# A change to a kernel

A Trainium2 kernel in raw Bass. Each change is traced through the code before it is run; then its result is given, and at the end why.

## The inputs

From the reference program:

~~~python
kernel_name = 'mk_adj_resnorm_d2_adj_r2_2f5a1f'
_drawn_inputs = setup_inputs
def setup_inputs(seed: int=0):
    np.random.seed(seed)
    _w = jnp.asarray
    def _rec_inputs():
        import jax
        import jax.numpy as jnp
        _gk = jax.random.key(seed)
        x = -9.806e-05 + 1 * jax.random.normal(jax.random.fold_in(_gk, 1), (4096, 64), jnp.float32)
        _a = jax.random.bernoulli(jax.random.fold_in(_gk, 2), 0.000488281, (4096, 4096))
        _a = jnp.logical_or(_a, jnp.swapaxes(_a, -1, -2))
        _a = jnp.logical_or(_a, jnp.eye(4096, dtype=bool))
        adj = _a.astype(jnp.int32)
        return (x, adj)
    x, adj = _rec_inputs()
    def _L0_gnn_setup():
        import jax, jax.numpy as jnp
        import numpy as np
        N = 4096
        D = 64
        NEG_INF = -9000000000000000.0
        LEAKY_SLOPE = 0.01
        key = jax.random.key(seed)
        k1, k2, k3 = jax.random.split(key, 3)
        h = jax.random.normal(k1, (N, D), dtype=jnp.float32)
        adj = jax.random.randint(k2, (N, N), 0, 2, dtype=jnp.int32)
        bound = float(np.sqrt(6.0 / (2 * D + 1)))
        a = jax.random.uniform(k3, (2 * D, 1), dtype=jnp.float32, minval=-bound, maxval=bound)
        return {'h': h, 'adj': adj, 'a': a}
    _L0_gnn_all = _L0_gnn_setup()
    _L0_gnn_in = {k: v for k, v in _L0_gnn_all.items() if k in ('a',)}
    del _L0_gnn_all
    def _L1_gnn_setup():
        import jax, jax.numpy as jnp
        import numpy as np
        ALPHA = 0.2
        NEG_INF = -9000000000000000.0
        key = jax.random.key(seed)
        k1, k2, k3, k4 = jax.random.split(key, 4)
        N, F_IN, F_OUT = (512, 64, 64)
        h = jax.random.normal(k1, (N, F_IN), dtype=jnp.float32)
        adj = jax.random.randint(k2, (N, N), 0, 2, dtype=jnp.int32)
        lim_W = 1.414 * np.sqrt(6.0 / (F_IN + F_OUT))
        W = jax.random.uniform(k3, (F_IN, F_OUT), minval=-lim_W, maxval=lim_W, dtype=jnp.float32)
        lim_a = 1.414 * np.sqrt(6.0 / (2 * F_OUT + 1))
        a = jax.random.uniform(k4, (2 * F_OUT, 1), minval=-lim_a, maxval=lim_a, dtype=jnp.float32)
        return {'h': h, 'adj': adj, 'W': W, 'a': a}
    _L1_gnn_all = _L1_gnn_setup()
    _L1_gnn_in = {k: v for k, v in _L1_gnn_all.items() if k in ('W', 'a')}
    del _L1_gnn_all
    return {'x': x, 'adj': adj, 'L0_gnn_a': _L0_gnn_in['a'], 'L1_gnn_W': _L1_gnn_in['W'], 'L1_gnn_a': _L1_gnn_in['a']}
def setup_inputs(seed=0):
    import zlib
    import numpy as np
    out = dict(_drawn_inputs(seed))
    spreads = {}
    factors = {}
    for name, (base, spread) in spreads.items():
        noise = np.random.default_rng([zlib.crc32(name.encode()), seed]).standard_normal(out[name].shape)
        drawn = base * np.exp(spread * noise) if base else spread * noise
        out[name] = jnp.asarray(drawn.astype(out[name].dtype))
    for name, factor in factors.items():
        out[name] = (out[name] * factor).astype(out[name].dtype)
    return out
~~~

## The kernel

This version passes the check below. Parts that the changes do not touch are left out, as marked.

~~~python
from contextlib import ExitStack
import concourse.bass as bass
from concourse import mybir
P = 128
N = 4096
F = 64
NQ = 8
TI = 4
KB = 8
NB = 4
ROWS = TI * P
KP = 2
NU = KB // KP
UW = KP * P
FD = F + 1
PD = F + 2
SPLIT = 3
WC = SPLIT * FD
SR = 8
MR = 4
SLOPE = (0.01, 0.2)
# ... lines 22 to 31 left out
LEAD = 2
LOOKS = (3, 5, 6)
LATE_LOOKS = (2, 4, 5, 6, 3)
# ... lines 35 to 41 stand in the diff
AX = mybir.AxisListType
F32 = mybir.dt.float32
BF16 = mybir.dt.bfloat16
# ... lines 45 to 51 left out
def fast_attention(nc, x, adj, a0, w1, a1, x1_dram, out, flag, stored):
    with ExitStack() as ctx:
        def sb(name, shape, dt):
            return ctx.enter_context(nc.sbuf_tensor(name, shape, dt))
        def ps(name, shape, dt):
            return ctx.enter_context(nc.psum_tensor(name, shape, dt))
        def sem(name):
            return ctx.enter_context(nc.semaphore(name))
        mask_t = sb("mask_t", [P, NQ, NU, TI * P], U32)
# ... lines 61 to 67 left out
        val = sb("val", [P, KB * NB, FD], F32)
        split = sb("split", [P, 2, NB, 2, 2, FD], F32)
        x_chunks = sb("x_chunks", [P, NQ * TI, F], F32)
# ... lines 71 to 74 left out
        ident = sb("ident", [P, P], F32)
        ones = sb("ones", [P, 1], F32)
        share = sb("share", [P, 1], F32)
        att1 = sb("att1", [F, 2], F32)
        proj = sb("proj", [P, 2, PD], F32)
# ... lines 80 to 85 stand in the diff
        acol = sb("acol", [P, 2, 2, NQ, TI], F32)
        stat = sb("stat", [P, 2], F32)
        gst = sb("gst", [2, 4], F32)
# ... lines 89 to 93 left out
        lone = sb("lone", [P, TI], F32)
        small = sb("small", [P, 6, TI], F32)
        bst = sb("bst", [P, TI, 6], F32)
# ... lines 97 to 103 stand in the diff
        wt = xout[0:F, :, :].rearrange("p t d -> p (t d)")[:, 0:P]
        acc = [ps(f"acc{t}", [P, 512], F32) for t in range(TI)]
        tb = ps("tb", [P, TI, P], F32)
        pg = ps("pg", [P, 512], F32)
        srcb = ps("srcb", [P, 2, 512], F32)
# ... lines 109 to 114 stand in the diff
        ones_set = sem("ones_set")
        ident_zero = sem("ident_zero")
        ident_set = sem("ident_set")
        ones_col = sem("ones_col")
        proj_zero = sem("proj_zero")
        wt_turned = sem("wt_turned")
        wt_copied = sem("wt_copied")
# ... lines 122 to 128 stand in the diff
        d_set = sem("d_set")
        looked = sem("looked")
        packed = sem("packed")
# ... lines 132 to 144 left out
        dcen_set = sem("dcen_set")
        b_set = sem("b_set")
# ... lines 147 to 179 left out
        out_end = sem("out_end")
        adj_v = adj.rearrange("(q p t) (u j) -> q u p t j", t=TI, p=P, u=NU)
# ... lines 182 to 188 stand in the diff
            return wmov[:, layer].rearrange("p (g b) c -> p g b c", b=NB)[:, i]
        def top_of(i):
            return parts_of(i).rearrange("p b s r c -> p (b s r c)").bitcast(BF16)\
                .rearrange("p (b s r c h) -> p b s r c h", b=NB, s=2, r=2, h=2)[:, :, :, :, :, 1]
# ... lines 193 to 195 left out
        mask_pairs = mask_t[:, :, :, :].rearrange("p q u i -> p (q u) i")
# ... lines 197 to 215 left out
        def is_first(q):
            return isinstance(q, int) and q == 0
        def is_second(q):
            return isinstance(q, int) and q == 1
# ... lines 220 to 240 left out
        def pair_ahead(layer, q, k):
            if layer == 1 or k % KP or is_last(q) and k == KB - KP or is_first(q) and k < KB - KP:
                return None
            return next_pair(q, k // KP)
        def mask_at(block):
# ... lines 246 to 257 stand in the diff
            return layer, q - 1, NQ * layer + q - 1
        def multiply(eng, ops, layer, i):
            n = NQ * layer + i
            g = i
            cs = slice(NB * g, NB * g + NB)
# ... lines 263 to 266 left out
            eng.wait_ge(b_set, b_lots(layer, g))
# ... lines 268 to 270 left out
            ops.tensor_tensor(parts_of(i)[:, :, :, 0, :], val[:, cs, :].unsqueeze(2).broadcast_to([P, NB, 2, FD]),
                              bcol[:, :, cs].rearrange("p s b -> p b s").unsqueeze(3).broadcast_to([P, NB, 2, FD]),
                              ALU.mult).then_inc(w_prod, 1)
        def epilogue_sums(eng, ops, layer, q, Q):
# ... lines 275 to 287 left out
            ops.tensor_tensor(num, num, tmp, ALU.add).then_inc(done, 1)
        def epilogue_empty_rows(eng, ops, layer, q, Q):
# ... lines 290 to 295 left out
            ops.tensor_tensor(den, num[:, :, F], zero_row, ALU.add).then_inc(done, 1)
            eng.wait_ge(mean_set, layer + 1)
            ops.tensor_tensor(tmpf, wide(zero_row, F), meanv[:, :].unsqueeze(1)
                                    .broadcast_to([P, TI, F]), ALU.mult).then_inc(done, 1)
            eng.wait_ge(done, base + 6)
            ops.tensor_tensor(numf, numf, tmpf, ALU.add).then_inc(done, 1)
        def epilogue_divide(eng, ops, layer, q, Q):
# ... lines 303 to 306 left out
            ops.tensor_tensor(numf, numf, wide(rden, F), ALU.mult).then_inc(done, 1)
            eng.wait_ge(done, base + 8)
            if layer == 1:
# ... lines 310 to 316 left out
                ops.tensor_scalar(tmpf, tmpf, -1.0, None, ALU.add).then_inc(done, 1)
                eng.wait_ge(done, base + 11)
                ops.tensor_tensor(numf, numf, tmpf, ALU.add).then_inc(done, 1)
                eng.wait_ge(done, base + 12)
            if layer == 0:
                ops.tensor_tensor(numf, numf, val[:, TI * q:TI * q + TI, 0:F], ALU.add).then_inc(done, 1)
            else:
                eng.wait_ge(res_landed, 16 * (q + 1))
                ops.tensor_tensor(numf, numf, resid[:, :, :], ALU.add).then_inc(done, 1)
        def epilogue_norm(eng, ops, layer, q, Q):
# ... lines 327 to 330 left out
            ops.tensor_scalar(var, mv[:, :, 1], EPS, None, ALU.add).then_inc(done, 1)
# ... lines 332 to 335 left out
        def epilogue_end(eng, ops, layer, q, Q):
# ... lines 337 to 345 left out
            ops.tensor_tensor(xout[:, :, :], numf, wide(rstd, F), ALU.mult).then_inc(done, 1)
        block = ctx.enter_context(nc.Block())
        @block.sync
# ... lines 349 to 354 stand in the diff
                sp.dma_start(att1[:, 1 - i:2 - i], a1[i * F:(i + 1) * F, :]).then_inc(w_landed, 16)
            def store(layer, q):
                sp.wait_ge(pdone[layer], EPI[layer] * (q + 1))
                sp.dma_start((x1_v if layer == 0 else out_v)[q], xout[:, :, :].rearrange("p t d -> p (t d)"))\
                    .then_inc(stored, 16)
            def load_resid(q):
                if later(q):
                    sp.wait_ge(pdone[1], EPI[1] * q - 4)
                sp.wait_ge(stored, 16 * NQ)
                sp.dma_start(resid[:, :, :].rearrange("p t d -> p (t d)"), x1_v[q]).then_inc(res_landed, 16)
# ... lines 365 to 369 left out
            all_supertiles(sp, body)
            sp.wait_ge(out_end, 1)
            sp.dma_start(out_v[NQ - 1], xout[:, :, :].rearrange("p t d -> p (t d)")).then_inc(stored, 16)
        @block.gpsimd
        def _(pool):
# ... lines 375 to 388 stand in the diff
                elif later(q):
                    pool.wait_ge(packed, pairs(q - 1, u))
# ... lines 391 to 418 stand in the diff
                done = before(layer, q)
                stages = {0: epilogue_sums, 1: epilogue_empty_rows, 2: epilogue_divide, 4: epilogue_norm,
                          5: epilogue_end}
                loads = {0: (0,), 3: (1,), 5: (2,), 6: (3,)} if layer == 0 and not (is_first(q) or is_last(q)) else {}
                groups = {}
                if layer == 0 and not (is_first(q) or is_second(q) or is_third(q)):
# ... lines 425 to 448 left out
            def add_values(g):
                pool.wait_ge(grp_set, 3 * g + 1)
                v = val[:, NB * g:NB * g + NB, 0:F]
                if g == 0:
                    nc.gpsimd.tensor_tensor(vsum[:, :, :], v[:, 0:2], v[:, 2:4], ALU.add).then_inc(val_summed, 1)
# ... lines 454 to 467 left out
            nc.gpsimd.tensor_tensor(lone_mean, wide(lone[:, :], F), meanv[:, :].unsqueeze(1).broadcast_to([P, TI, F]),
                                    ALU.mult).then_inc(lone_mean_set, 1)
            pool.wait_ge(var_end, 1)
            nc.gpsimd.tensor_tensor(rstd, var, mhalf, ALU.pow).then_inc(rstd_end, 1)
        @block.scalar
        def _(act):
# ... lines 474 to 499 stand in the diff
                if odd:
                    even_out(b, b_lots(1, g) - 1, g)
            def exps_of_s(layer, q0, q1):
                act.wait_ge(scen_set, s_lots(layer, q0))
                for side, scale in ((0, 1 - SLOPE[layer]), (1, SLOPE[layer] - 1)):
                    nc.scalar.activation(acol[:, layer, side, q0:q1, :].rearrange("p q t -> p (q t)"),
                                         scen[:, side, TI * q0:TI * q1], ACT.Exp, scale=scale).then_inc(a_set, 1)
            def keep_parts(layer, i):
                n = NQ * layer + i
                w = weights_of(layer, i).rearrange("p b (s c) -> p b s c", s=2)[:, :, :, 0:2 * FD]
                act.wait_ge(w_vec, WEIGH * n + 1)
                nc.scalar.copy(w, top_of(i).rearrange("p b s r c -> p b s (r c)")).then_inc(w_act, 1)
            def copy_turned(g):
# ... lines 513 to 516 left out
                nc.scalar.copy(xt[:, :, :], pg[:, 0:TI * F].rearrange("p (h i) -> p h i", i=P)).then_inc(xt_set, 1)
            def group_values(g):
# ... lines 519 to 521 left out
                vv = val[:, :, :].rearrange("p (g b) c -> p g b c", b=NB)
                dd = dcol[:, 1, :].rearrange("p (g b) -> p g b", b=NB)
                nc.scalar.copy(vv[:, g, :, 0:F], v[:, :, 0:F]).then_inc(grp_set, 1)
                nc.scalar.copy(dd[:, g, :], v[:, :, F]).then_inc(grp_set, 1)
                nc.scalar.copy(scol[:, 1, g, :], v[:, :, F + 1]).then_inc(grp_set, 1)
            def elu(q):
                act.wait_ge(pdone[1], EPI[1] * q + 9)
                nc.scalar.activation(tmp[:, :, 0:F], tmp[:, :, 0:F], ACT.Exp).then_inc(elu_exp, 1)
            def compare(layer, q, k):
                Q = NQ * layer + q
                u = KB * Q + k
# ... lines 533 to 539 stand in the diff
                for b in range(NB):
                    c = NB * k + b
                    ins = nc.scalar.activation(neg[:, k % SR, :, b], srcb[:, q % 2, :], ACT.Sign,
                                               bias=dcol[:, layer, c:c + 1])
                ins.then_inc(signs, 1)
            def body(layer, q):
                done = before(layer, q)
                for k in range(KB):
                    if layer == 1 and is_first(q) and k == KB - 1:
# ... lines 549 to 568 stand in the diff
                    if layer == 0 and is_last(q):
                        if k == 4:
                            exps_of_group(q - 2, 1)
                        if k == 5:
                            keep_parts(1, q - 3)
                    if layer == 1 and is_first(q):
# ... lines 575 to 597 left out
            nc.scalar.activation(tmp[:, :, 0:F], tmp[:, :, 0:F], ACT.Exp).then_inc(elu_exp, 1)
        @block.vector
        def _(dve):
            def look(n, made):
                dve.wait_ge(masked, made)
# ... lines 603 to 630 left out
            def find_max(layer, chunks):
                nc.vector.tensor_reduce(stat[:, 0:1], dcol[:, layer, 0:chunks], AX.X, ALU.max).then_inc(stat_set, 1)
            def spread_max(layer):
                dve.wait_ge(stat_turned, layer + 1)
                nc.vector.tensor_reduce(gst[0:1, 0:1], stat_bank(layer)[0:1, 0:P], AX.X, ALU.max).then_inc(gst_set, 1)
            def centre(layer, dst, src):
                dve.wait_ge(cmax_set, layer + 1)
                nc.vector.tensor_scalar(dst, src, cmax[:, layer, 0:1], ABOVE,
                                        ALU.subtract, ALU.min).then_inc(dcen_set, 1)
            def centre_group(g):
                centre(1, by_group(dcen)[:, g], by_group(dcol[:, 1, :])[:, g])
# ... lines 642 to 644 left out
            def clip_s(layer, q0, q1):
                flat, cs = scol[:, layer, q0:q1, :].rearrange("p q t -> p (q t)"), slice(TI * q0, TI * q1)
                nc.vector.tensor_scalar(scen[:, 0, cs], flat, cmax[:, layer, 0:1], 0.0, ALU.add, ALU.min)\
# ... lines 648 to 659 stand in the diff
                nc.vector.tensor_copy(scur[:, :], scol[:, layer, q, :]).then_inc(scur_set, 1)
            def weigh(layer, i):
                n = NQ * layer + i
# ... lines 663 to 671 left out
            def negative(layer, q, k):
# ... lines 673 to 675 left out
                if layer == 0:
                    dve.wait_ge(masked, k + 1 if is_first(q) else pieces(q, m))
# ... lines 678 to 689 left out
            def sum_parts(layer, q, Q, tiles=range(TI)):
# ... lines 691 to 694 left out
                for t in tiles:
# ... lines 696 to 699 left out
                    nc.vector.tensor_reduce(
                        part[:, t, :, :],
                        acc[t][:, 0:2 * WC].rearrange("p (s r c) -> p s c r", s=2, r=SPLIT),
                        AX.X, ALU.add).then_inc(acc_free, 1)
# ... lines 704 to 706 left out
            def take_stats(layer, q, Q):
# ... lines 708 to 710 left out
                dve.wait_ge(bn_part, TI * (Q + 1))
                apart(dve, q)
# ... lines 713 to 719 stand in the diff
                dve.wait_ge(looked, NU * NQ + 1)
                nc.vector.tensor_reduce(strange[:, :], odd[:, :], AX.X, ALU.max).then_inc(limits, 1)
# ... lines 722 to 726 left out
                nc.vector.tensor_reduce(ok[:, 0:1], lim[:, :, :].rearrange("p a b -> p (a b)"), AX.X, ALU.min)\
# ... lines 728 to 730 left out
            def set_flag():
                dve.wait_ge(ok_turned, 1)
                nc.vector.tensor_reduce(ok[0:1, 1:2], pg[0:1, P:2 * P], AX.X, ALU.min).then_inc(ok_set, 1)
                dve.wait_ge(ok_set, 3)
                nc.vector.tensor_scalar(flag[0:1, 0:1], ok[0:1, 1:2], 0.5, None, ALU.is_lt).then_inc(flag_set, 1)
            def take_mean(layer):
                dve.wait_ge(mean_ps, layer + 1)
                shares = pg[:, :] if layer == 0 else pg[:, 0:2 * F]
                nc.vector.tensor_reduce(meanv[:, :], shares.rearrange("p (c f) -> p f c", f=F), AX.X, ALU.add)\
                    .then_inc(mean_set, 1)
            def times(c0, c1, which, out):
# ... lines 742 to 773 stand in the diff
                done = before(1, 0)
                for k in range(KB):
# ... lines 776 to 802 left out
            def body(layer, q):
# ... lines 804 to 808 left out
                for k in range(KB):
# ... lines 810 to 818 left out
                    if layer == 0 and is_first(q) and k < KB - 1:
                        extract_single(k + 1)
                    if pair_ahead(layer, q, k):
                        pack(*pair_ahead(layer, q, k))
                    elif k and pair_ahead(layer, q, k - 1):
# ... lines 824 to 829 stand in the diff
                        if k == 2:
                            take_reciprocal(*done[0:2])
                        if k == 3:
                            take_stats(*done)
                    if layer == 0 and is_third(q) and k in LOOKS:
                        look(LOOKS.index(k), pieces(1, NU - 1))
                    if layer == 1 and not is_first(q):
                        if is_second(q) and k in sorted(LATE_LOOKS[:FEWER]):
                            look(len(LOOKS) + sorted(LATE_LOOKS[:FEWER]).index(k), pieces(NQ - 1, NU - 1))
                        if not (is_second(q) or is_last(q)) and k in LATE_LOOKS:
                            look(5 * q - 10 + len(LOOKS) + FEWER + sorted(LATE_LOOKS).index(k), pieces(NQ - 1, NU - 1))
# ... lines 841 to 844 left out
                    if layer == 1 and is_second(q) and k == 1:
                        take_mean(1)
# ... lines 847 to 870 stand in the diff
                        elif layer == 0:
                            set_scur(NQ, 1, 0)
                    if layer == 0 and is_third(q):
                        if k == 1:
                            dve.wait_ge(grp_set, 3 * CENTRES)
                            find_max(1, NB * CENTRES)
# ... lines 877 to 889 left out
            def finish():
# ... lines 891 to 894 left out
                def sum_tile(t):
# ... lines 896 to 899 left out
                    nc.vector.tensor_reduce(
                        part[:, t, :, :],
                        acc[t][:, 0:2 * WC].rearrange("p (s r c) -> p s c r", s=2, r=SPLIT),
                        AX.X, ALU.add).then_inc(tile_summed, 1)
                def add_sides(t):
                    dve.wait_ge(side_scaled, t + 1)
                    nc.vector.scalar_tensor_tensor(num[:, t, :], part[:, t, 1, :], acol[:, 1, 1, q, t:t + 1],
                                                   num[:, t, :], ALU.mult, ALU.add).then_inc(tile_added, 1)
# ... lines 908 to 916 left out
                nc.vector.tensor_tensor(den, num[:, :, F], lone[:, :], ALU.add).then_inc(rows_end, 1)
                dve.wait_ge(lone_mean_set, 1)
                nc.vector.tensor_tensor(numf, numf, lone_mean, ALU.add).then_inc(rows_end, 1)
# ... lines 920 to 923 left out
                nc.vector.tensor_tensor(numf, numf, wide(rden, F), ALU.mult).then_inc(rows_end, 1)
# ... lines 925 to 927 left out
                nc.vector.scalar_tensor_tensor(numf, numf, 0.0, resid[:, :, :], ALU.max, ALU.add).then_inc(rows_end, 1)
                dve.wait_ge(rows_end, 4)
                dve.wait_ge(elu_exp, NQ)
                nc.vector.scalar_tensor_tensor(numf, tmpf, -1.0, numf, ALU.add, ALU.add).then_inc(rows_end, 1)
                dve.wait_ge(rows_end, 5)
                for t in range(TI):
                    ins = nc.vector.bn_stats(bst[:, t, :], num[:, t, 0:F])
                ins.then_inc(rows_end, 1)
                dve.wait_ge(rows_end, 6)
                for t in range(TI):
                    ins = nc.vector.bn_aggr(mv[:, t, :], bst[:, t, :])
                ins.then_inc(rows_end, 1)
                dve.wait_ge(rows_end, 7)
                nc.vector.tensor_scalar(var, mv[:, :, 1], EPS, None, ALU.add).then_inc(var_end, 1)
# ... lines 942 to 945 left out
                nc.vector.tensor_tensor(xout[:, :, :], numf, wide(rstd, F), ALU.mult).then_inc(out_end, 1)
# ... lines 947 to 949 left out
        def _(pe):
            def turn_words(words, piece):
                if later(piece):
                    pe.wait_ge(masked, piece)
                for t in range(TI):
                    ins = nc.tensor.transpose(tb[:, t, :], words[:, t, :], ident[:, :])
                ins.then_inc(turned, 1)
            def turn_single(k):
                pe.wait_ge(adj_landed[k // KP][k % KP], 16)
# ... lines 959 to 962 left out
            def spread_rows(Q, bank):
# ... lines 964 to 968 left out
                for t in range(TI):
                    ins = nc.tensor.transpose(srcb[:, bank, t * P:(t + 1) * P], scur[:, t:t + 1].broadcast_to([P, P]),
                                              ident[:, :])
                ins.then_inc(spread, 1)
            def turn_stat(layer):
                pe.wait_ge(stat_set, layer + 1)
                nc.tensor.transpose(stat_bank(layer)[0:1, 0:P], stat[:, 0:1], ident[:, :]).then_inc(stat_turned, 1)
            def spread_stat(layer):
                pe.wait_ge(gst_set, layer + 1)
                nc.tensor.matmul(stat_bank(layer)[:, P:P + 1], ones[0:1, 0:1].broadcast_to([1, P]), gst[0:1, 0:1], start=True, stop=True)\
                    .then_inc(max_spread, 1)
            def turn_group(g):
# ... lines 981 to 985 left out
                if is_second(g):
                    pe.wait_ge(cmax_set, 2)
                apart(pe, g)
                for h in range(TI // 2):
                    ins = nc.tensor.transpose(pg[:, h * P:(h + 1) * P],
# ... lines 991 to 996 stand in the diff
                                           proj[:, :, :].rearrange("p t c -> p (t c)"), start=True, stop=True)
                ins.then_inc(projected, 1)
            def products(layer, q, k, between):
# ... lines 1000 to 1003 left out
                if is_first(q):
# ... lines 1005 to 1009 left out
                for t in range(TI):
# ... lines 1011 to 1015 left out
                    for b in range(NB):
                        c = NB * k + b
                        for side, m in enumerate((pos8[:, k % MR], neg8[:, k % SR])):
                            first = k == 0 and b == 0 and side == 0
                            last = k == KB - 1 and b == NB - 1 and side == 1
                            ins = nc.tensor.matmul(
                                acc[t][:, side * WC:(side + 1) * WC], m[:, t * P:(t + 1) * P, b],
                                wmov[:, layer, c, side * WC:(side + 1) * WC], start=first, stop=last, skip_group_check=True)
                    if k == KB - 1 and t < TI - 1:
                        ins.then_inc(acc_ready, 1)
                ins.then_inc(mm_done, 1)
            def one_tile(t, k):
                for b in range(NB):
                    c = NB * k + b
                    for side, m in enumerate((pos8[:, k % MR], neg8[:, k % SR])):
                        last = k == KB - 1 and b == NB - 1 and side == 1
                        ins = nc.tensor.matmul(
# ... lines 1033 to 1035 left out
            def last_two_steps():
# ... lines 1037 to 1042 left out
                    one_tile(t, KB - 1).then_inc(acc_ready, 1)
                one_tile(2, KB - 2)
                one_tile(2, KB - 1).then_inc(acc_ready, 1)
# ... lines 1046 to 1070 stand in the diff
                done = before(layer, q)
                for k in range(KB):
                    def between():
                        if layer == 0 and is_first(q) and k + LEAD < KB:
                            turn_single(k + LEAD)
# ... lines 1076 to 1082 stand in the diff
                                             start=True, stop=True).then_inc(mean_ps, 1)
                        if layer == 0 and is_third(q) and k == 2:
                            spread_stat(1)
# ... lines 1086 to 1090 left out
                        if layer == 1 and is_first(q) and k == 4:
# ... lines 1092 to 1097 left out
                    if layer == 1 and is_last(q) and k == 6:
                        pe.wait_ge(ok_set, 2)
                        nc.tensor.transpose(pg[0:1, P:2 * P], ok[:, 0:1], ident[:, :]).then_inc(ok_turned, 1)
# ... lines 1101 to 1111 left out
def general_attention(nc, x, adj, a0, w1, a1, out):
# ... lines 1113 to 1116 left out
    with ExitStack() as ctx:
        def sb(name, shape, dt):
            return ctx.enter_context(nc.sbuf_tensor(name, shape, dt))
        def sem(name):
            return ctx.enter_context(nc.semaphore(name))
# ... lines 1122 to 1125 left out
        ident = sb("g_ident", [P, P], F32)
# ... lines 1127 to 1147 left out
        spread_ps = ctx.enter_context(nc.psum_tensor("g_spread_ps", [P, TI, P], F32))
        turn_ps = ctx.enter_context(nc.psum_tensor("g_turn_ps", [P, 2, TI, P], F32))
        sum_ps = ctx.enter_context(nc.psum_tensor("g_sum_ps", [P, F], F32))
# ... lines 1151 to 1184 left out
        def _(sp):
            sp.dma_start(xg[:, 0], x.rearrange("(t p) d -> p t d", p=P)).then_inc(landed, 16)
# ... lines 1187 to 1189 left out
            sp.dma_start(wg[:, :], w1).then_inc(landed, 16)
            for layer in range(2):
                def row_tile(r):
                    n = R * layer + r
                    if not isinstance(n, int) or n > 0:
                        sp.wait_ge(tile_done, n)
                    sp.dma_start(adj_t[:, :], adj.rearrange("(t p) j -> t p j", p=P)[r]).then_inc(adj_landed, 16)
                    if layer == 1:
                        sp.wait_ge(tile_done, n + 1)
                        sp.dma_start(out.rearrange("(t p) d -> t p d", p=P)[r], o[:, :]).then_inc(stored, 16)
# ... lines 1200 to 1202 left out
            sp.wait_ge(stored, 16 * R)
        @block.gpsimd
        def _(pool):
            nc.gpsimd.memset(ident[:, :], 0.0).then_inc(ident_zero, 1)
# ... lines 1207 to 1215 left out
        def _(act):
            for layer in range(2):
                with act.Fori(0, R) as r:
# ... lines 1219 to 1221 left out
                    nc.scalar.activation(e[:, :], e[:, :], ACT.Exp, bias=nmax[:, :]).then_inc(exps, 1)
                    if layer == 1:
                        act.wait_ge(rows_done[1], ROW_STEPS[1] * r + 2)
                        nc.scalar.activation(low[:, :], low[:, :], ACT.Exp).then_inc(low_exp, 1)
        @block.tensor
        def _(pe):
            pe.wait_ge(constants, 2)
            pe.wait_ge(landed, 16 * 4)
            for layer in range(2):
                if layer == 1:
                    with pe.Fori(0, R) as c:
                        pe.wait_ge(chunk_copied, c + 1)
                        pe.nop(nofuse=True)
                        nc.tensor.transpose(xct_ps[:, :], xc[:, :], ident[:, :]).then_inc(chunk_turned, 1)
# ... lines 1236 to 1240 left out
                for g in range(G):
                    if layer or g:
                        pe.wait_ge(d_row_set, G * layer + g)
                    for t in range(TI):
                        c = TI * g + t
                        ins = nc.tensor.matmul(spread_ps[:, t, :], d_col[:, c:c + 1].broadcast_to([P, P]), ident[:, :],
                                               start=True, stop=True)
                    ins.then_inc(d_spread, 1)
                with pe.Fori(0, R) as r:
# ... lines 1250 to 1252 left out
                    def turn(g):
# ... lines 1254 to 1256 left out
                        for t in range(TI):
                            c = TI * g + t
                            ins = nc.tensor.transpose(turn_ps[:, g % 2, t, :], e[:, c * P:(c + 1) * P], ident[:, :])
                        ins.then_inc(w_turned, 1)
                    turn(0)
                    for g in range(G):
# ... lines 1263 to 1266 left out
                        for t in range(TI):
                            c = TI * g + t
                            ins = nc.tensor.matmul(sum_ps[:, :], pt[:, g % 2, t, :], values(layer)[:, c, :],
# ... lines 1270 to 1394 left out
~~~

## The check

Each version is built for the chip and then run in the instruction-level simulator with its race detector on. The run must end, and the outputs must be finite and agree with the reference within bounds. A version can fail by a data race, a semaphore race, a deadlock, NaN or inf, wrong values, a read of memory that it has not written, or a refusal by the build. The simulator fills memory that was never written with NaN and refuses most reads of bytes that still belong to an earlier tile. The race detector takes semaphore waits and drains, with what follows from them, as order. Queue order serves between TensorE's matmuls and transposes, except in the row-tile case below; on another engine it does not order a compute instruction's write after an earlier compute instruction's read, whatever the distance. It also counts as data races, when nothing orders them, two engines on one PSUM bank and 32-partition quadrant, reads included; two matmuls from different row tiles of one tiling mode into one bank and quadrant; and two Pool instructions in which different Q7 cores both read or both write the same 16 partitions, the cores being counted from each operand's start partition. A wait on an engine's compute instruction covers its earlier compute instructions. Most reads of SBUF or PSUM bytes last written under another tensor's name are refused, padding included.

## Change 1, to the kernel above

~~~diff
--- before.py
+++ after.py
@@ -35,7 +35,9 @@
 FEWER = 4
 WEIGH = 2
 XP = 4
-MEAN_STEPS = (2, 4)
+MEAN_STEPS = (4, 5, 6, 7)
+LOTS = ((0, 1), (1, 2), (2, 4))
+AT_W, AT_A, AT_D = 0, 128, 256
 SUMS = 0
 ALU = mybir.AluOpType
 ACT = mybir.ActivationFunctionType
@@ -80,6 +82,7 @@
         dcol = sb("dcol", [P, 2, KB * NB], F32)
         scol = sb("scol", [P, 2, NQ, TI], F32)
         scur = sb("scur", [P, TI], F32)
+        ablk = sb("ablk", [P, 4], F32)
         dcen = sb("dcen", [P, KB * NB], F32)
         scen = sb("scen", [P, 2, NQ * TI], F32)
         bcol = sb("bcol", [P, 2, KB * NB], F32)
@@ -97,7 +100,8 @@
         mv = sb("mv", [P, TI, 2], F32)
         def spare(q):
             return mask_t[:, q, :, :].rearrange("p u i -> p (u i)").bitcast(F32).rearrange("p (t d) -> p t d", d=F)
-        s_prod, d_prod = spare(NQ - 1), spare(NQ - 2)
+        s_prod, d_prod = spare(NQ - 1)[:, 0:2 * TI], spare(NQ - 1)[:, 2 * TI:4 * TI]
+        xt_all = mask_t[:, NQ - 2, :, :].rearrange("p u i -> p (u i)").bitcast(F32).rearrange("p (n i) -> p n i", i=P)
         spare_rows = resid[:, :, :].rearrange("p t d -> p (t d)")
         att0 = spare_rows[:, 0:2 * F].rearrange("p (s d) -> p s d", s=2)
         wl1 = spare_rows[:, 2 * F:3 * F]
@@ -109,6 +113,13 @@
         x_landed = [sem(f"x_landed{i}") for i in range(XP)]
         val_set = sem("val_set")
         a_landed = sem("a_landed")
+        ablk_zero = sem("ablk_zero")
+        ablk_landed = sem("ablk_landed")
+        share_set = sem("share_set")
+        x_turned = sem("x_turned")
+        xt_act = sem("xt_act")
+        xt_dve = sem("xt_dve")
+        sd_made = sem("sd_made")
         w_landed = sem("w_landed")
         adj_landed = [[sem(f"adj_landed{i}_{h}") for h in range(KP)] for i in range(NU)]
         res_landed = sem("res_landed")
@@ -122,7 +133,6 @@
         wa_ready = sem("wa_ready")
         proj_set = sem("proj_set")
         s_first = sem("s_first")
-        s_next = sem("s_next")
         d_mult = sem("d_mult")
         s_set = sem("s_set")
         proj_low = sem("proj_low")
@@ -182,7 +192,7 @@
         x_v = x.rearrange("(h q p t) d -> h p q (t d)", h=XP, t=TI, p=P)
         x1_v = x1_dram.rearrange("(q p t) d -> q p (t d)", t=TI, p=P)
         out_v = out.rearrange("(q p t) d -> q p (t d)", t=TI, p=P)
-        half, piece = NQ * TI // 2, NQ * TI // XP
+        piece = NQ * TI // XP
         def parts_of(i):
             return split[:, is_odd(i)]
         def weights_of(layer, i):
@@ -246,12 +256,14 @@
             return block // KP, block % KP
         def is_weak(g):
             return mask_at(g)[1] == 1
+        def lot_of(g):
+            return [NB * g < piece * h1 for h0, h1 in LOTS].index(True)
         def b_lots(layer, g):
             if layer == 0:
-                return 3 if is_weak(g) else 2
-            return 3 + 2 * (g + 1)
+                return 3 * lot_of(g) + (3 if is_weak(g) else 2)
+            return 3 * len(LOTS) + 2 * (g + 1)
         def s_lots(layer, q):
-            return 6 if layer else 2 if q < 2 else 4
+            return 4 if layer else 2
         def before(layer, q):
             if is_first(q):
                 return None if layer == 0 else (0, NQ - 1, NQ - 1)
@@ -349,6 +361,11 @@
         def _(sp):
             sp.dma_start(att0[:, :, :], a0.rearrange("(s d) o -> o s d", s=2).partition_broadcast(P)
                          .rearrange("p o s d -> p (o s) d")).then_inc(a_landed, 16)
+            sp.wait_ge(ablk_zero, 1)
+            for s in range(2):
+                for i in range(2):
+                    sp.dma_start(ablk[i * F:(i + 1) * F, 2 * s + i:2 * s + i + 1], a0[s * F:(s + 1) * F, :])\
+                        .then_inc(ablk_landed, 16)
             for i in range(2):
                 sp.dma_start(wl1[i * F:(i + 1) * F, :], w1).then_inc(w_landed, 16)
             for i in range(2):
@@ -375,14 +392,14 @@
             nc.gpsimd.memset(ident[:, :], 0.0).then_inc(ident_zero, 1)
             nc.gpsimd.memset(odd[:, :], 0).then_inc(looked, 1)
             nc.gpsimd.memset(ones[:, :], 1.0).then_inc(ones_set, 1)
-            nc.gpsimd.memset(share[:, :], 1.0 / N).then_inc(ones_set, 1)
+            nc.gpsimd.memset(ablk[:, :], 0.0).then_inc(ablk_zero, 1)
             nc.gpsimd.memset(mhalf, -0.5).then_inc(ones_set, 1)
             pool.wait_ge(ident_zero, 1)
             nc.gpsimd.affine_select(out=ident[:, :], in_=ident[:, :], compare_op=ALU.not_equal, fill=1.0,
                                     base=0, pattern=[[-1, P]], channel_multiplier=1).then_inc(ident_set, 1)
             nc.gpsimd.memset(val[:, :, F:FD], 1.0).then_inc(ones_col, 1)
             nc.gpsimd.memset(proj[:, :, :], 0.0).then_inc(proj_zero, 1)
-            pool.wait_ge(ones_set, 3)
+            pool.wait_ge(ones_set, 2)
             def load_adj(q, u):
                 if is_second(q):
                     pool.wait_ge(turned, KP * (u + 1))
@@ -391,28 +408,24 @@
                 for h in range(KP):
                     cs = slice(h * P * NB, (h + 1) * P * NB)
                     nc.gpsimd.dma_start(enc8[h][:, u, :, cs], adj_v[q, u][:, :, cs]).then_inc(adj_landed[u][h], 16)
-            pool.wait_ge(x_landed[0], 16)
+            pool.wait_ge(a_landed, 16)
             load_adj(0, 0)
             pool.wait_ge(x_landed[2], 16)
             load_adj(0, 1)
-            pool.wait_ge(w_landed, 16 * 4)
-            pool.wait_ge(proj_zero, 1)
-            for i in range(2):
-                nc.gpsimd.tensor_copy(proj[i * F:(i + 1) * F, i, 0:F], wl1[i * F:(i + 1) * F, :]).then_inc(proj_low, 1)
-                pool.wait_ge(proj_low, i + 1)
-            pool.wait_ge(a_landed, 16)
-            pool.wait_ge(x_landed[1], 16)
-            pool.wait_ge(d_mult, XP)
-            nc.gpsimd.tensor_tensor(s_prod[:, TI:half], x_chunks[:, TI:half],
-                                    att0[:, 0, :].unsqueeze(1).broadcast_to([P, half - TI, F]), ALU.mult)\
-                .then_inc(s_next, 1)
             load_adj(0, 2)
-            pool.wait_ge(val_set, 2)
             pool.wait_ge(ones_col, 1)
             for i in range(KB):
+                if NB * i % piece == 0:
+                    pool.wait_ge(val_set, NB * i // piece + 1)
                 multiply(pool, nc.gpsimd, 0, i)
                 if i == 0:
                     load_adj(0, NU - 1)
+                    pool.wait_ge(w_landed, 16 * 4)
+                    pool.wait_ge(proj_zero, 1)
+                    for j in range(2):
+                        nc.gpsimd.tensor_copy(proj[j * F:(j + 1) * F, j, 0:F], wl1[j * F:(j + 1) * F, :])\
+                            .then_inc(proj_low, 1)
+                        pool.wait_ge(proj_low, j + 1)
                 if i % KP == 1:
                     load_adj(1, i // KP)
             def body(layer, q):
@@ -474,26 +487,29 @@
             for h in range(XP):
                 act.dma_start(x_chunks[:, h * piece:(h + 1) * piece].rearrange("p (k b) d -> p k (b d)", b=NB), x_v[h])\
                     .then_inc(x_landed[h], 16)
-            act.wait_ge(x_landed[0], 16)
-            act.wait_ge(x_landed[1], 16)
-            nc.scalar.copy(val[:, 0:half, 0:F], x_chunks[:, 0:half]).then_inc(val_set, 1)
-            act.wait_ge(x_landed[2], 16)
-            act.wait_ge(x_landed[3], 16)
-            nc.scalar.copy(val[:, half:, 0:F], x_chunks[:, half:]).then_inc(val_set, 1)
-            act.wait_ge(wt_turned, 1)
-            nc.scalar.copy(wt[:, :], tb[0:F, 0, :]).then_inc(wt_copied, 1)
-            def exps_of_d(layer, c0, c1, n):
+            act.wait_ge(ones_set, 1)
+            nc.scalar.activation(share[:, :], ones[:, :], ACT.Copy, scale=1.0 / N).then_inc(share_set, 1)
+            for h in range(XP):
+                cs = slice(h * piece, (h + 1) * piece)
+                act.wait_ge(x_landed[h], 16)
+                nc.scalar.copy(val[:, cs, 0:F], x_chunks[:, cs]).then_inc(val_set, 1)
+            for h in range(1, XP - 1):
+                act.wait_ge(x_turned, h)
+                nc.scalar.copy(xt_all[:, TI * (h - 1):TI * h, :], acc[h][:, :].rearrange("p (n i) -> p n i", i=P))\
+                    .then_inc(xt_act, 1)
+            def exps_of_lot(n):
+                c0, c1 = (piece * h for h in LOTS[n])
                 act.wait_ge(dcen_set, n + 1)
                 nc.scalar.activation(bcol[:, 0, c0:c1], dcen[:, c0:c1], ACT.Exp).then_inc(b_set, 1)
-                nc.scalar.activation(bcol[:, 1, c0:c1], dcen[:, c0:c1], ACT.Exp, scale=SLOPE[layer])\
-                    .then_inc(b_set, 1)
+                nc.scalar.activation(bcol[:, 1, c0:c1], dcen[:, c0:c1], ACT.Exp, scale=SLOPE[0]).then_inc(b_set, 1)
+                even_out(bcol[:, :, c0:c1].rearrange("p s (g b) -> p s g b", b=NB)[:, :, 1::2, :], 3 * n + 2)
             def even_out(weak, sets, g=0):
                 act.wait_ge(b_set, sets)
                 apart(act, g)
                 nc.scalar.activation(weak, weak, ACT.Copy, scale=WEAKER).then_inc(b_set, 1)
             def exps_of_group(g, odd):
                 d, b = by_group(dcen), bcol[:, :, :].rearrange("p s (g b) -> p s g b", b=NB)[:, :, g]
-                act.wait_ge(dcen_set, g + 2)
+                act.wait_ge(dcen_set, g + 1 + len(LOTS))
                 apart(act, g)
                 nc.scalar.activation(b[:, 0], d[:, g], ACT.Exp)
                 nc.scalar.activation(b[:, 1], d[:, g], ACT.Exp, scale=SLOPE[1]).then_inc(b_set, 2 - odd)
@@ -533,7 +549,7 @@
                 if k == 0:
                     act.wait_ge(spread, Q + 1)
                 if layer == 0 and is_first(q):
-                    act.wait_ge(d_set, k // KP + 1)
+                    act.wait_ge(d_set, lot_of(k) + 1)
                 if later(u - SR + 1):
                     act.wait_ge(mm_done, u - SR + 1)
                 apart(act, q)
@@ -549,20 +565,18 @@
                         copy_turned(NQ - 1)
                         group_values(NQ - 1)
                         exps_of_group(NQ - 1, 1)
+                    if layer == 0 and is_first(q) and k == 0:
+                        exps_of_lot(0)
                     compare(layer, q, k)
                     if layer == 0 and is_first(q):
-                        if k == 0:
-                            exps_of_d(0, 0, KB * NB, 0)
-                        else:
-                            if k == 1:
-                                even_out(bcol[:, :, :].rearrange("p s (g b) -> p s g b", b=NB)[:, :, 1::2, :], 2)
-                            keep_parts(0, k - 1)
+                        if k in (1, 3):
+                            exps_of_lot(k // KP + 1)
+                        keep_parts(0, k)
+                        if k == 2:
+                            act.wait_ge(wt_turned, 1)
+                            nc.scalar.copy(wt[:, :], pg[0:F, AT_W:AT_W + P]).then_inc(wt_copied, 1)
                         if k == 6:
-                            exps_of_s(0, 0, 2)
-                    if layer == 0 and is_second(q) and k == 0:
-                        keep_parts(0, KB - 1)
-                    if layer == 0 and is_second(q) and k == KB - 1:
-                        exps_of_s(0, 2, NQ)
+                            exps_of_s(0, 0, NQ)
                     if layer == 0 and not (is_first(q) or is_second(q) or is_last(q)):
                         if k == 6:
                             exps_of_group(q - 2, is_odd(q))
@@ -648,12 +662,23 @@
                     .then_inc(scen_set, 1)
                 nc.vector.tensor_scalar(scen[:, 1, cs], flat, cmax[:, layer, 0:1], 0.0, ALU.add, ALU.max)\
                     .then_inc(scen_set, 1)
-            def sum_s(q0, q1, sums):
-                dve.wait_ge(s_next, 1)
-                dve.wait_ge(s_first, 2 if q1 == NQ else 1)
-                nc.vector.tensor_reduce(scol[:, 0, q0:q1, :].rearrange("p q t -> p (q t)"), s_prod[:, TI * q0:TI * q1],
-                                        AX.X, ALU.add).then_inc(s_set, 1)
-                dve.wait_ge(s_set, sums)
+            def sum_s(q):
+                cs = slice(TI * q, TI * q + TI)
+                times(TI * q, TI * q + TI, 0, s_prod).then_inc(s_first, 1)
+                dve.wait_ge(s_first, q + 1)
+                nc.vector.tensor_reduce(scol[:, 0, q, :], s_prod[:, cs], AX.X, ALU.add).then_inc(s_set, 1)
+            def take_pieces(n):
+                h0, h1 = LOTS[n]
+                c0, c1 = piece * h0, piece * h1
+                made = pg[:, AT_D + 2 * (c0 - piece):AT_D + 2 * (c1 - piece)].rearrange("p (n s j) -> p s n j", s=2, j=2)
+                dve.wait_ge(sd_made, h1 - 1)
+                for col, s, done in ((dcol[:, 0, c0:c1], 1, d_set),
+                                     (scol[:, 0].rearrange("p q t -> p (q t)")[:, c0:c1], 0, s_set)):
+                    nc.vector.tensor_copy(col.rearrange("p (n j) -> p n j", j=2), made[:, s]).then_inc(done, 1)
+            def centre_lot(n):
+                c0, c1 = (piece * h for h in LOTS[n])
+                dve.wait_ge(d_set, n + 1)
+                centre(0, dcen[:, c0:c1], dcol[:, 0, c0:c1])
             def set_scur(Q, layer, q):
                 if later(Q):
                     dve.wait_ge(spread, Q)
@@ -713,7 +738,7 @@
                 for t in range(TI):
                     nc.vector.bn_aggr(mv[:, t, :], bst[:, t, :]).then_inc(bn_done, 1)
             def find_limits(layer):
-                dve.wait_ge(dcen_set, NQ + 1 if layer else 1)
+                dve.wait_ge(dcen_set, len(LOTS) + NQ * layer)
                 for i, op in enumerate((ALU.min, ALU.max)):
                     nc.vector.tensor_reduce(lim[:, i, layer:layer + 1], dcen[:, :], AX.X, op).then_inc(limits, 1)
             def judge():
@@ -742,32 +767,22 @@
                 return nc.vector.tensor_tensor(out[:, c0:c1], x_chunks[:, c0:c1], over_rows(att0[:, which, :], c1 - c0),
                                                ALU.mult)
             dve.wait_ge(a_landed, 16)
-            def sum_d(h):
-                dve.wait_ge(d_mult, h + 1)
-                cs = slice(h * piece, (h + 1) * piece)
-                nc.vector.tensor_reduce(dcol[:, 0, cs], d_prod[:, cs], AX.X, ALU.add).then_inc(d_set, 1)
             dve.wait_ge(x_landed[0], 16)
             times(0, piece, 1, d_prod).then_inc(d_mult, 1)
-            times(0, TI, 0, s_prod).then_inc(s_first, 1)
-            sum_d(0)
-            dve.wait_ge(s_first, 1)
-            nc.vector.tensor_reduce(scol[:, 0, 0, :], s_prod[:, 0:TI], AX.X, ALU.add).then_inc(s_set, 1)
+            dve.wait_ge(d_mult, 1)
+            nc.vector.tensor_reduce(dcol[:, 0, 0:piece], d_prod[:, :], AX.X, ALU.add).then_inc(d_set, 1)
+            dve.wait_ge(d_set, 1)
+            find_max(0, piece)
+            sum_s(0)
             dve.wait_ge(s_set, 1)
             set_scur(0, 0, 0)
-            for h in range(1, XP):
-                dve.wait_ge(x_landed[h], 16)
-                times(h * piece, (h + 1) * piece, 1, d_prod).then_inc(d_mult, 1)
-                sum_d(h)
-            dve.wait_ge(d_set, XP)
-            find_max(0, KB * NB)
-            dve.wait_ge(proj_zero, 1)
-            dve.wait_ge(wa_ready, 1)
-            for i in range(2):
-                nc.vector.tensor_copy(proj[i * F:(i + 1) * F, i, F:PD], tb[i * F:(i + 1) * F, 1, 0:2])\
-                    .then_inc(proj_set, 1)
             spread_max(0)
+            sum_s(1)
             take_max(0)
-            centre(0, dcen[:, :], dcol[:, 0, :])
+            centre_lot(0)
+            dve.wait_ge(x_turned, XP - 1)
+            nc.vector.tensor_copy(xt_all[:, TI * (XP - 2):TI * (XP - 1), :],
+                                  acc[XP - 1][:, :].rearrange("p (n i) -> p n i", i=P)).then_inc(xt_dve, 1)
             extract_single(0)
             weigh(0, 0)
             def change_layers():
@@ -824,6 +839,9 @@
                         extract(*pair_ahead(layer, q, k - 1))
                     if done is not None and k == SUMS:
                         sum_parts(*done, range(TI // 2, TI))
+                    if layer == 0 and is_first(q) and k < len(LOTS) - 1:
+                        take_pieces(k + 1)
+                        centre_lot(k + 1)
                     if layer == 0 and is_first(q) and k < KB - 1:
                         weigh(0, k + 1)
                     if done is not None and done[0] == 0:
@@ -847,24 +865,20 @@
                     if layer == 1 and is_second(q) and k == 3:
                         find_limits(1)
                     if layer == 0 and is_first(q):
-                        if k == 1:
-                            sum_s(1, 2, 2)
                         if k == 4:
-                            clip_s(0, 0, 2)
+                            dve.wait_ge(s_set, 4)
+                            clip_s(0, 0, NQ)
+                        if k == 3:
+                            dve.wait_ge(proj_zero, 1)
+                            dve.wait_ge(wa_ready, 1)
+                            for i in range(2):
+                                nc.vector.tensor_copy(proj[i * F:(i + 1) * F, i, F:PD],
+                                                      pg[i * F:(i + 1) * F, AT_A:AT_A + 2]).then_inc(proj_set, 1)
                     if layer == 0 and is_second(q):
                         if k == 1:
                             take_mean(0)
-                        if k == 2:
-                            sum_s(2, 4, 3)
                         if k == 3:
-                            dve.wait_ge(val_set, 2)
                             find_limits(0)
-                        if k == 4:
-                            times(half, NQ * TI, 0, s_prod).then_inc(s_first, 1)
-                        if k == 5:
-                            sum_s(4, NQ, 4)
-                        if k == 6:
-                            clip_s(0, 2, NQ)
                     if k == 2:
                         if not is_last(q):
                             set_scur(Q + 1, layer, q + 1)
@@ -991,6 +1005,8 @@
                                               xout[:, 2 * h:2 * h + 2, :].rearrange("p t d -> p (t d)"), ident[:, :])
                 ins.then_inc(rows_turned, 1)
             def project_group(g):
+                if is_first(g):
+                    pe.wait_ge(proj_low, 2)
                 pe.wait_ge(xt_set, g + 1)
                 for h in range(TI // 2):
                     ins = nc.tensor.matmul(pg[:, 2 * h * PD:2 * (h + 1) * PD], xt[:, h, :],
@@ -1046,25 +1062,42 @@
                 one_tile(3, KB - 2).then_inc(mm_done, 1)
                 one_tile(3, KB - 1).then_inc(mm_done, 1)
             def mean_pass(h):
-                pe.wait_ge(x_landed[h], 16)
+                if h == 0:
+                    pe.wait_ge(share_set, 1)
+                    pe.wait_ge(proj_set, 2)
+                    pe.wait_ge(s_set, 4)
+                    pe.wait_ge(x_landed[0], 16)
                 ins = nc.tensor.matmul(pg[:, :], share[:, :].broadcast_to([P, P]), x_chunks[:, h * piece:(h + 1) * piece],
                                        start=h == 0, stop=h == XP - 1)
                 if h == XP - 1:
                     ins.then_inc(mean_ps, 1)
-            pe.wait_ge(ones_set, 3)
-            mean_pass(0)
+            def turn_piece(h):
+                pe.wait_ge(x_landed[h], 16)
+                for n in range(TI):
+                    c = h * piece + 2 * n
+                    ins = nc.tensor.transpose(acc[h][:, n * P:(n + 1) * P],
+                                              x_chunks[:, c:c + 2, :].rearrange("p t d -> p (t d)"), ident[:, :])
+                ins.then_inc(x_turned, 1)
+            def project_piece(h):
+                if h < XP - 1:
+                    pe.wait_ge(xt_act, h)
+                else:
+                    pe.wait_ge(xt_dve, 1)
+                for n in range(TI * (h - 1), TI * h):
+                    ins = nc.tensor.matmul(pg[:, AT_D + 4 * n:AT_D + 4 * n + 4], xt_all[:, n, :], ablk[:, :],
+                                           start=True, stop=True)
+                ins.then_inc(sd_made, 1)
+            pe.wait_ge(ones_set, 2)
             pe.wait_ge(ident_set, 1)
-            pe.wait_ge(w_landed, 16 * 4)
-            nc.tensor.transpose(tb[0:F, 0, :], wl1[:, :], ident[:, :]).then_inc(wt_turned, 1)
+            turn_piece(1)
+            turn_stat(0)
+            turn_piece(2)
+            spread_stat(0)
             spread_rows(0, 0)
-            pe.wait_ge(wt_copied, 1)
-            nc.tensor.matmul(tb[:, 1, 0:2], wt[:, :], att1[:, :], start=True, stop=True).then_inc(wa_ready, 1)
-            turn_stat(0)
-            spread_stat(0)
-            pe.wait_ge(proj_set, 2)
-            pe.wait_ge(proj_low, 2)
+            turn_piece(3)
             turn_single(0)
-            mean_pass(1)
+            pe.wait_ge(ablk_landed, 16 * 4)
+            project_piece(1)
             turn_single(1)
             def body(layer, q):
                 Q = NQ * layer + q
@@ -1076,7 +1109,16 @@
                         elif pair_ahead(layer, q, k):
                             turn_pair(*pair_ahead(layer, q, k))
                         if layer == 0 and is_first(q) and k in MEAN_STEPS:
-                            mean_pass(XP - len(MEAN_STEPS) + MEAN_STEPS.index(k))
+                            mean_pass(MEAN_STEPS.index(k))
+                        if layer == 0 and is_first(q) and k == 0:
+                            project_piece(2)
+                            project_piece(3)
+                            pe.wait_ge(w_landed, 16 * 4)
+                            nc.tensor.transpose(pg[0:F, AT_W:AT_W + P], wl1[:, :], ident[:, :]).then_inc(wt_turned, 1)
+                        if layer == 0 and is_first(q) and k == 2:
+                            pe.wait_ge(wt_copied, 1)
+                            nc.tensor.matmul(pg[:, AT_A:AT_A + 2], wt[:, :], att1[:, :], start=True, stop=True)\
+                                .then_inc(wa_ready, 1)
                         if layer == 1 and is_second(q) and k == 0:
                             pe.wait_ge(val_summed, 2 * NQ - 1)
                             nc.tensor.matmul(pg[:, 0:2 * F], share[:, :].broadcast_to([P, P]), vsum[:, :, :],
~~~

### Trace

1. The hunks in order.
- Constants: `MEAN_STEPS` (4..7), `LOTS`, `AT_W, AT_A, AT_D` = 0, 128, 256, columns of `pg`.
- New SBUF `ablk` [128, 4].
- `s_prod`, `d_prod`: 8 chunks each of `spare(7)`; `xt_all` [128, 16, 128] over `mask_t[:, 6]`.
- Seven new semaphores; `s_next` and `half` removed.
- `lot_of`, `b_lots`, `s_lots` recounted.
- SP: four DMAs of `a0` into `ablk`.
- Pool: `share` memset becomes `ablk` memset; `ones_set` 3 to 2; `proj` copies move into the `multiply` loop; per-piece `val_set` waits; `d_mult` wait and `s_prod` product removed.
- ACT: writes `share`, four `val` copies, `acc[1..2]` into `xt_all`; `exps_of_lot`; `d_set` wait by lot; `wt` read from `pg`.
- DVE: `sum_s`, `take_pieces`, `centre_lot`, `find_limits`, new preamble, `proj` copy at k=3.
- PE: `turn_piece`, `project_piece`, `mean_pass` in body, transpose and matmul into `pg`.

2. `ablk` and `share`. Memset gives `ablk_zero`, SP waits, four [64, 1] DMAs reach 64, PE waits `16 * 4`. Column 2s+i holds half s of `a0` on partitions 64i..64i+63. A transposed pair has chunk j on partitions 64j.., so output column 2s+j is score s of chunk j, matching `"p (n s j) -> p s n j"`. `share` is written after `ones_set >= 1` (the `ones` memset is Pool's first increment) and read after `share_set`. Closed.

3. Shapes, piece = 8. `project_piece` n = 0..11 writes columns 256..303. Lot 1 (c 8..15) reads 256..271, lot 2 (c 16..31) reads 272..303. `d_prod` holds 8 chunks; `s_prod` q=0,1 uses 0..7. In bounds.

4. Counts. `lot_of`: g 0,1 give 0; 2,3 give 1; 4..7 give 2. Each lot adds 3 to `b_set`: `even_out` waits 2, 5, 8; layer 1 starts at 9, as in `b_lots`. `d_set` ends at 3, `s_set` at 4 (two `sum_s`, two `take_pieces`). `dcen_set` is 3 after layer 0's lots; group g waits g+4 (old g+2 with one lot). `s_lots` 2 and 4 fit one `clip_s` per layer. All agree.

5. `acc[1..3]` as transpose staging. ACT copies `acc[h]` after `x_turned >= h`, DVE copies `acc[3]` after 3. Does `products(0,0,0)` overwrite them too early? Its masks come from `compare`, issued on ACT after both copies, and from DVE work issued after the `xt_dve` copy; a wait on a later compute instruction of an engine covers its earlier compute instructions. The waits at lines 1000 to 1015 are left out. The `first` matmul clears the bank's bits, so side 1 overwrites. No fault visible.

6. `pg` readers in the preamble. `stat_bank(0)` is left out. If it is `pg`, `take_max(0)` reads it on DVE, and `project_piece(1)` waits only `ablk_landed` and `xt_act >= 1`. `turn_single(1)` waits `masked`, but comes afterwards. `turn_single(0)` waits are partly left out. Undecided.

7. Is `pg` shared between PE and DVE without order? It is [128, 512] fp32, one bank; the Trainium skill, PSUM — Partial Sum Buffer, states that two engines on one bank and quadrant collide even at disjoint columns. PE order: `project_piece(1)` (`sd_made` 1), `turn_single(1)`, then in `between()` at k=0: `turn_single(2)`, `project_piece(2)`, `project_piece(3)`, transpose into `pg[0:F, 0:128]`. DVE at k=0: `take_pieces(1)` waits `sd_made >= 1` and reads columns 256..271, all partitions.

8. What does PE know of DVE at `project_piece(2)`? Its own wait is `xt_act >= 2`, an ACT copy from the preamble. `turn_single(2)` calls `turn_words`, which waits `masked >= piece`; with `piece` 2 that is `extract_single(1)`, issued at DVE k=0 before `take_pieces(1)`. The earlier matmuls of k=0 need the mask of `negative(0,0,0)`, which cannot depend on `take_pieces(1)`; lines 810 to 818 precede it. They need `wmov` for c 0..3, from `weigh(0, 0)` in the DVE preamble and `keep_parts(0, 0)`, which waits `w_vec >= 1`. None of these covers the read. `weigh(0, 1)` follows `take_pieces(1)`, but feeds k=1.

9. The other direction: `take_pieces(1)` waits `sd_made >= 1` only, so it is not after pieces 2 and 3. Could earlier DVE waits at k=0 cover them? `extract_single(1)` needs `turned` from `turn_single(1)`, before the body. `turn_single(2)` itself needs `extract_single(1)`, and no printed wait lies between that and `take_pieces(1)` (`pair_ahead` is None for q=0, k<6; `done` is None). So the DVE read of `pg` and the PE writes of `project_piece(2)`, `(3)` and the `wl1` transpose are unordered both ways. The old code kept these early results in `tb`, guarded by `proj_set`. Where `between` is called within `products`, and what `products` waits on first (1000 to 1015), is left out; an ordering there would need a DVE event of k=0's end, which the printed code never supplies for step 0.

10. Later `pg` traffic shows the same pattern. `take_pieces(2)` at DVE k=1 waits `sd_made >= 3`, incremented on piece 3's last matmul; the `wl1` transpose follows that matmul in the same bank, so the wait does not cover it. Unless DVE's k=1 already knows a later PE event: `extract_single(2)` needs `turn_single(2)`, earlier than the transpose; mask slot waits (`MR` 4, `SR` 8) start later. Unordered too. ACT's `wt` copy at k=2 reads `pg` after `compare(0,0,2)` (`d_set >= 2`) and `keep_parts(0,2)` (`w_vec >= 5`, from `weigh(0,2)` after `take_pieces(2)`), so ACT against DVE closes there. The `AT_A` matmul waits `wt_copied`; `mean_pass(0)` waits `proj_set >= 2` and `s_set >= 4`. Those close.

11. Deadlock. ACT k=1 `exps_of_lot(1)` needs `centre_lot(1)` at DVE k=0, needing `sd_made >= 1` from the PE preamble. `weigh(0,2)` at DVE k=1 needs lot 1 exps, from ACT k=1 after `keep_parts(0,0)`; available. `weigh(0,4)` at k=3 needs ACT k=3, whose `wt` copy needs only PE k=0. No cycle found.

12. Values. The maximum is now taken over 8 chunks only; the `ABOVE` clip and flag code exist for that, with constants left out. Removed Pool waits (`d_mult`, `x_landed[1]`) guarded the removed product. `mask_t[:, 6..7]` are overwritten by mask writes many steps later, after `sd_made >= 3` and `s_set >= 4` are seen by DVE.

13. Weighing. Counts, shapes and initial writes hold. The fault on the printed lines is the `pg` bank: the `take_pieces(1)` read against `project_piece(2)`/`(3)`, then `take_pieces(2)` against the `wl1` transpose. It is a missing order, present on every schedule, and is met in step k=0 of the first supertile, before any value error. Unprinted waits could close it, but two separate pairs would both need closing. The forecast is a data race.

Verdict before the run: it fails with a data race (chance of passing: 17 in 100).

### Result

The version failed with a data race.

~~~text
PsumBankConflict: PSUM bank conflict (core 0): PE WRITE(pg) and the earlier DVE READ(pg) both use PSUM bank 5, partitions 0-31, and nothing orders them: the earlier instruction is DVE instruction #20 and engine PE is only synchronized with DVE instructions through #18.
Prior Instruction I-1786 : DVE TensorCopy out=[dt.float32@scol_set+8:[[64, 128], [1, 8]]] in=[dt.float32@pg_set+256:[[512, 128], [4, 4], [1, 2]]]  update:S[s_set]++1
Current Instruction I-3586 :  PE Matmult wait:S[xt_act]>=2 out=[dt.float32@pg_set+272:[[512, 128], [1, 4]]] in=[dt.float32@ablk_set:[[4, 128], [1, 4]], dt.float32@mask_t_set+12800:[[16384, 128], [1, 128]]] start_tensor_calc=True stop_tensor_calc=True tile_size=(128, 128) tile_position=(0, 0) 
~~~

## Trying a fix

Steps 7 to 9 found this fault: `project_piece(2)` writes `pg` column 272 after only `xt_act >= 2`, while DVE #20, the `s_set` copy of `take_pieces(1)`, reads from column 256; PE knows DVE through #18. Step 10's pair, `take_pieces(2)` against the `wl1` transpose, needs the same cure.

~~~diff
--- before.py
+++ after.py
@@ -1112,6 +1112,9 @@
                             mean_pass(MEAN_STEPS.index(k))
                         if layer == 0 and is_first(q) and k == 0:
+                            pe.wait_ge(s_set, 3)
                             project_piece(2)
                             project_piece(3)
+                        if layer == 0 and is_first(q) and k == 1:
+                            pe.wait_ge(s_set, 4)
                             pe.wait_ge(w_landed, 16 * 4)
                             nc.tensor.transpose(pg[0:F, AT_W:AT_W + P], wl1[:, :], ident[:, :]).then_inc(wt_turned, 1)
~~~

`s_set` reaches 3 with the last read of `take_pieces(1)` and 4 with that of `take_pieces(2)`, so both PE writes follow them. The transpose moves to k=1, after `turn_single(2)` has fed the DVE step it waits for; `wt_copied` is still needed only at k=2. No cycle shows on the printed lines. The risk is a wait in the left-out lines of `products` or `negative`, or a later fault in this large change that the first one hid. Chance of passing: 72 in 100.

The patched version passed the check.

The run confirms that the two `s_set` waits and the moved transpose pass together; the patched version was not run on a chip. Neither half was tried alone, so the `s_set, 4` wait and the move are not proven needed. This cures the fault by real order and keeps the change's layout; it gives up overlap of PE's `pg` writes with DVE's copies. That `turn_single(2)` feeds the DVE step rests on left-out lines. `mean_pass(0)` now repeats `s_set >= 4`.

## Why change 1 failed

The rule comes from the Trainium skill, PSUM — Partial Sum Buffer: two engines on one bank and quadrant at once collide even at disjoint columns, raising `PSUM_COLLISION`, and colliding reads mostly return wrong data. A chip would be harmed whenever the two overlap in time. Before the change the scores were reduced in SBUF, and the `wl1` transpose and `att1` product lay in `tb`, so DVE had no score copies to make from `pg`.

The trace in hindsight. Steps 7 to 9 decided it and named the reported pair. Step 10's second pair, `take_pieces(2)` against the transpose, was not run alone; the patched version orders it.

False: step 9, "old code kept these early results in `tb`"; only the `wl1` transpose and `att1` product were there. Step 11, "ACT k=3, whose `wt` copy"; the copy is at `k == 2`.

Left-out lines carried steps 5, 8 (`turn_single` calling `turn_words`), 10 (`w_vec >= 5` closing ACT against DVE) and 12. The message confirms step 8's gap. The patched version leaves `project_piece(1)` unchanged, which settles step 6's doubt for the simulator only.

To carry over. When a change packs several results into disjoint columns of one PSUM bank, check each access to that bank by TensorE, VectorE or ScalarE against every access by another of these engines in the same 32-partition quadrant, reads included. Each such pair needs an order by semaphore waits or drains, with what follows from them, in one direction or the other, and a wait on a producer's count does not cover writes issued after it.
